# Router logits recast as split float32r matmuls on 16 rows, with a narrower evacuation and transpose, and a reordered stretch of the tensor engine's round

A Trainium2 kernel in raw Bass, reviewed for correctness before it was run.

## The reference

~~~python
import numpy as np
import jax
import jax.numpy as jnp
def _softmax(x, axis=-1):
    return jax.nn.softmax(x, axis=axis)
def _gelu(x):
    return jax.nn.gelu(x, approximate=True)
def _silu(x):
    return jax.nn.silu(x)
def _sigmoid(x):
    return jax.nn.sigmoid(x)
def _layernorm(x, axis=-1, eps=1e-05):
    m = jnp.mean(x, axis=axis, keepdims=True)
    v = jnp.var(x, axis=axis, keepdims=True)
    return (x - m) / jnp.sqrt(v + eps)
def _scatter_add(tgt, idx, src, axis=0):
    return tgt.at[idx].add(src)
def _segment_sum(src, seg, n):
    return jax.ops.segment_sum(src, seg, n)
kernel_name = 'mk_hybrid_d1_jaxref_r4_2a12a3'
def setup_inputs(seed: int=0):
    np.random.seed(seed)
    _w = jnp.asarray
    def _L0_attn_a_setup():
        import jax, jax.numpy as jnp
        import numpy as np
        B, T, HM = (2, 512, 256)
        HEADS = 16
        DK = HM // 2 // HEADS
        DV = HM // HEADS
        LOW_RANK = 16
        GATE_NORM = 16.0
        EPS = 1e-05
        def _ln(x, w, b):
            m = x.mean(-1, keepdims=True)
            v = ((x - m) ** 2).mean(-1, keepdims=True)
            return (x - m) * jax.lax.rsqrt(v + EPS) * w + b
        def _rms(x, w):
            return x * jax.lax.rsqrt((x * x).mean(-1, keepdims=True) + EPS) * w
        def _gla(q, k, v, gk):
            def step(S, inp):
                qt, kt, vt, gt = inp
                S = jnp.exp(gt)[..., None] * S + kt[..., None] * vt[..., None, :]
                return (S, jnp.einsum('bhk,bhkv->bhv', qt, S))
            xs = tuple((jnp.moveaxis(a, 1, 0) for a in (q, k, v, gk)))
            S0 = jnp.zeros((q.shape[0], q.shape[2], q.shape[3], v.shape[3]), q.dtype)
            _, o = jax.lax.scan(step, S0, xs)
            return jnp.moveaxis(o, 0, 1)
        key = jax.random.key(seed)
        ks = jax.random.split(key, 12)
        def p(k, shape, s=0.02):
            return jax.random.normal(k, shape, jnp.float32) * s
        return dict(x=jax.random.normal(ks[0], (B, T, HM), jnp.float32), ln_w=jnp.ones((HM,), jnp.float32), ln_b=jnp.zeros((HM,), jnp.float32), Wq=p(ks[1], (HM, HEADS * DK)), Wk=p(ks[2], (HM, HEADS * DK)), Wv=p(ks[3], (HM, HEADS * DV)), gk_w1=p(ks[4], (HM, LOW_RANK)), gk_w2=p(ks[5], (LOW_RANK, HEADS * DK)), gk_b2=jnp.zeros((HEADS * DK,), jnp.float32), Wg=p(ks[6], (HM, HEADS * DV)), rms_w=jnp.ones((DV,), jnp.float32), Wo=p(ks[7], (HEADS * DV, HM)), W1=p(ks[8], (HM, 2 * HM)), b1=jnp.zeros((2 * HM,), jnp.float32), W2=p(ks[9], (2 * HM, HM)), b2=jnp.zeros((HM,), jnp.float32))
    _L0_attn_a_in = _L0_attn_a_setup()
    def _L0_attn_b_setup():
        import jax, jax.numpy as jnp
        import numpy as np
        key = jax.random.key(seed)
        ks = jax.random.split(key, 6)
        B_, S, D, N = (8, 1024, 256, 16)
        return {'x': jax.random.normal(ks[0], (B_, S, D), dtype=jnp.float32), 'A': jax.random.normal(ks[1], (N, N), dtype=jnp.float32), 'B': jax.random.normal(ks[2], (D, N), dtype=jnp.float32), 'C': jax.random.normal(ks[3], (N, D), dtype=jnp.float32), 'W_out': jax.random.normal(ks[4], (D, D), dtype=jnp.float32) * 0.02, 'b_out': jax.random.normal(ks[5], (D,), dtype=jnp.float32) * 0.02}
    _L0_attn_b_in = _L0_attn_b_setup()
    def _L0_ffn_setup():
        import jax, jax.numpy as jnp
        import numpy as np
        K_TOP = 2
        key = jax.random.key(seed)
        k1, k2, k3 = jax.random.split(key, 3)
        B, S, H, E = (4, 512, 256, 8)
        hidden_states = jax.random.normal(k1, (B, S, H), dtype=jnp.float32)
        router_w = jax.random.normal(k2, (E, H), dtype=jnp.float32) * 0.02
        expert_weights = jax.random.normal(k3, (E, H, H), dtype=jnp.float32) * 0.02
        return {'hidden_states': hidden_states, 'router_w': router_w, 'expert_weights': expert_weights}
    _L0_ffn_in = _L0_ffn_setup()
    _d = {'L0_attn_a_x': _L0_attn_a_in['x'], 'L0_attn_a_ln_w': _L0_attn_a_in['ln_w'], 'L0_attn_a_ln_b': _L0_attn_a_in['ln_b'], 'L0_attn_a_Wq': _L0_attn_a_in['Wq'], 'L0_attn_a_Wk': _L0_attn_a_in['Wk'], 'L0_attn_a_Wv': _L0_attn_a_in['Wv'], 'L0_attn_a_gk_w1': _L0_attn_a_in['gk_w1'], 'L0_attn_a_gk_w2': _L0_attn_a_in['gk_w2'], 'L0_attn_a_gk_b2': _L0_attn_a_in['gk_b2'], 'L0_attn_a_Wg': _L0_attn_a_in['Wg'], 'L0_attn_a_rms_w': _L0_attn_a_in['rms_w'], 'L0_attn_a_Wo': _L0_attn_a_in['Wo'], 'L0_attn_a_W1': _L0_attn_a_in['W1'], 'L0_attn_a_b1': _L0_attn_a_in['b1'], 'L0_attn_a_W2': _L0_attn_a_in['W2'], 'L0_attn_a_b2': _L0_attn_a_in['b2'], 'L0_attn_b_A': _L0_attn_b_in['A'], 'L0_attn_b_B': _L0_attn_b_in['B'], 'L0_attn_b_C': _L0_attn_b_in['C'], 'L0_attn_b_W_out': _L0_attn_b_in['W_out'], 'L0_attn_b_b_out': _L0_attn_b_in['b_out'], 'L0_ffn_router_w': _L0_ffn_in['router_w'], 'L0_ffn_expert_weights': _L0_ffn_in['expert_weights']}
    _x0 = _d['L0_attn_a_x']
    _d['L0_attn_a_x'] = jax.random.normal(jax.random.fold_in(jax.random.key(seed), 1), (8, 1024, 256), dtype=_x0.dtype)
    del _x0
    return _d
def reference(L0_attn_a_x, L0_attn_a_ln_w, L0_attn_a_ln_b, L0_attn_a_Wq, L0_attn_a_Wk, L0_attn_a_Wv, L0_attn_a_gk_w1, L0_attn_a_gk_w2, L0_attn_a_gk_b2, L0_attn_a_Wg, L0_attn_a_rms_w, L0_attn_a_Wo, L0_attn_a_W1, L0_attn_a_b1, L0_attn_a_W2, L0_attn_a_b2, L0_attn_b_A, L0_attn_b_B, L0_attn_b_C, L0_attn_b_W_out, L0_attn_b_b_out, L0_ffn_router_w, L0_ffn_expert_weights):
    def _L0_attn_a_ref(x, ln_w, ln_b, Wq, Wk, Wv, gk_w1, gk_w2, gk_b2, Wg, rms_w, Wo, W1, b1, W2, b2):
        import jax, jax.numpy as jnp
        import numpy as np
        B, T, HM = (2, 512, 256)
        HEADS = 16
        DK = HM // 2 // HEADS
        DV = HM // HEADS
        LOW_RANK = 16
        GATE_NORM = 16.0
        EPS = 1e-05
        def _ln(x, w, b):
            m = x.mean(-1, keepdims=True)
            v = ((x - m) ** 2).mean(-1, keepdims=True)
            return (x - m) * jax.lax.rsqrt(v + EPS) * w + b
        def _rms(x, w):
            return x * jax.lax.rsqrt((x * x).mean(-1, keepdims=True) + EPS) * w
        def _gla(q, k, v, gk):
            def step(S, inp):
                qt, kt, vt, gt = inp
                S = jnp.exp(gt)[..., None] * S + kt[..., None] * vt[..., None, :]
                return (S, jnp.einsum('bhk,bhkv->bhv', qt, S))
            xs = tuple((jnp.moveaxis(a, 1, 0) for a in (q, k, v, gk)))
            S0 = jnp.zeros((q.shape[0], q.shape[2], q.shape[3], v.shape[3]), q.dtype)
            _, o = jax.lax.scan(step, S0, xs)
            return jnp.moveaxis(o, 0, 1)
        Bb, Tt, _ = x.shape
        h = _ln(x, ln_w, ln_b)
        q = (h @ Wq).reshape(Bb, Tt, HEADS, DK)
        k = (h @ Wk).reshape(Bb, Tt, HEADS, DK)
        v = (h @ Wv).reshape(Bb, Tt, HEADS, DV)
        gk = jax.nn.log_sigmoid(h @ gk_w1 @ gk_w2 + gk_b2) / GATE_NORM
        gk = gk.reshape(Bb, Tt, HEADS, DK)
        o = _gla(q * DK ** (-0.5), k, v, gk)
        g = (h @ Wg).reshape(Bb, Tt, HEADS, DV)
        o = _rms(o, rms_w) * (g * jax.nn.sigmoid(g))
        x = x + o.reshape(Bb, Tt, HEADS * DV) @ Wo
        h2 = _ln(x, ln_w, ln_b)
        return x + jax.nn.gelu(h2 @ W1 + b1, approximate=False) @ W2 + b2
    def _L0_attn_b_ref(x, A, B, C, W_out, b_out):
        import jax, jax.numpy as jnp
        import numpy as np
        xB = jnp.einsum('bsd,dn->sbn', x, B)
        h0 = jnp.zeros((x.shape[0], A.shape[0]), dtype=x.dtype)
        def step(h, xb_t):
            h = jnp.tanh(xb_t + h @ A.T)
            return (h, h)
        _, hs = jax.lax.scan(step, h0, xB)
        y = jnp.einsum('sbn,nd->bsd', hs, C)
        return y @ W_out.T + b_out
    def _L0_ffn_ref(hidden_states, router_w, expert_weights):
        import jax, jax.numpy as jnp
        import numpy as np
        K_TOP = 2
        B, S, H = hidden_states.shape
        x = hidden_states.reshape(-1, H)
        logits = x @ router_w.T
        probs = jax.nn.softmax(logits, axis=-1)
        topk_vals, topk_idx = jax.lax.top_k(probs, K_TOP)
        topk_w = topk_vals / (topk_vals.sum(-1, keepdims=True) + 1e-06)
        expert_out = jnp.einsum('nh,eho->eno', x, expert_weights)
        combined = jnp.take_along_axis(expert_out.transpose(1, 0, 2), topk_idx[:, :, None], axis=1)
        combined = combined.transpose(1, 0, 2)
        remap_bias = jnp.take_along_axis(probs, topk_idx, axis=1).T[:, :, None]
        weights = topk_w.T[:, :, None]
        out = ((combined + remap_bias) * weights).sum(axis=0)
        return out.reshape(B, S, H)
    x = L0_attn_a_x
    x = x + _L0_attn_a_ref(_layernorm(x, axis=-1), L0_attn_a_ln_w, L0_attn_a_ln_b, L0_attn_a_Wq, L0_attn_a_Wk, L0_attn_a_Wv, L0_attn_a_gk_w1, L0_attn_a_gk_w2, L0_attn_a_gk_b2, L0_attn_a_Wg, L0_attn_a_rms_w, L0_attn_a_Wo, L0_attn_a_W1, L0_attn_a_b1, L0_attn_a_W2, L0_attn_a_b2)
    x = x + _L0_ffn_ref(_layernorm(x, axis=-1), L0_ffn_router_w, L0_ffn_expert_weights)
    x = x + _L0_attn_b_ref(_layernorm(x, axis=-1), L0_attn_b_A, L0_attn_b_B, L0_attn_b_C, L0_attn_b_W_out, L0_attn_b_b_out)
    x = x + _L0_ffn_ref(_layernorm(x, axis=-1), L0_ffn_router_w, L0_ffn_expert_weights)
    return x
_drawn_inputs = setup_inputs
def setup_inputs(seed=0):
    import zlib
    import numpy as np
    out = dict(_drawn_inputs(seed))
    spreads = {'L0_attn_a_ln_w': (1.0, 0.2),
     'L0_attn_a_ln_b': (0.0, 0.303),
     'L0_attn_a_gk_b2': (0.0, 0.8),
     'L0_attn_a_rms_w': (1.0, 0.6),
     'L0_attn_a_b1': (0.0, 0.1),
     'L0_attn_a_b2': (0.0, 0.1)}
    factors = {'L0_attn_a_gk_w1': 8.0, 'L0_attn_a_gk_w2': 8.0, 'L0_attn_b_b_out': 4.831}
    for name, (base, spread) in spreads.items():
        noise = np.random.default_rng([zlib.crc32(name.encode()), seed]).standard_normal(out[name].shape)
        drawn = base * np.exp(spread * noise) if base else spread * noise
        out[name] = jnp.asarray(drawn.astype(out[name].dtype))
    for name, factor in factors.items():
        out[name] = (out[name] * factor).astype(out[name].dtype)
    return out
~~~

## The kernel before

This version passed the check below.

Parts that the change does not touch are left out, as marked.

~~~python
from contextlib import ExitStack
import concourse.bass as bass
import numpy as np
from concourse import mybir
F32 = mybir.dt.float32
F32R = mybir.dt.float32r
U32 = mybir.dt.uint32
ALU = mybir.AluOpType
ACT = mybir.ActivationFunctionType
AX = mybir.AxisListType
P = 128
B, T, D = 8, 1024, 256
TS = 32
ROUNDS = T // TS
TOK = B * TS
TILES = TOK // P
BQ = B // TILES
KC = D // P
HEADS, DK, DV = 16, 8, 16
HQ = 4
J = HEADS // HQ
RANK = 16
GATE_NORM = 16.0
FF = 512
FB = FF // P
E, TOPK = 8, 2
N = 16
NP = 128
NB = 3 * N
ROW_LEAD, ROW_REST = 64, 96
EPS = 1e-5
TOPK_EPS = 1e-6
QSCALE = float(DK) ** -0.5
MID = TS // 2 - 1
GMAX = 80.0 * GATE_NORM
PAIRS = E // 2
ROUTED = 32
GROUPS = TILES * PAIRS
VECTOR_GROUPS = TILES * (PAIRS - 1)
STAGES = 8
SKEW = STAGES - 1
PEELED = STAGES
BANK = {"Y0": 3, "Z": 2, "QK": 6, "VG0": 2, "VG1": 0, "KT": 6, "SD": 0, "O": 4, "OG": 7, "WO": 7, "Y1": 6, "F1A": 3,
    "F1B": 6, "F2": 6, "T1": 2, "L1": 1, "G1_0": 7, "G1_1": 2, "G1_2": 3, "G1_3": 1, "G1_4": 7, "G1_5": 6, "G1_6": 0,
    "G1_7": 7, "TR": 3, "RB": 5, "RO": 4, "T2": 0, "L2": 0, "G2_0": 2, "G2_1": 1, "G2_2": 7, "G2_3": 3, "G2_4": 2, "G2_5": 1,
    "G2_6": 0, "G2_7": 6}
BANK_ORDER = {
# ... lines 48 to 63 left out
C_ID, C_CAUSAL, C_HEAD, C_BLOCK, C_IOTA, C_RESET = 0, 128, 160, 164, 228, 236
C_PART = C_RESET + TOK
C_END = C_PART + 3
# ... lines 67 to 80 left out
def build(nc, x, wts, out):
    ctx = ExitStack()
    with ctx:
        def sb(name, shape, dt=F32):
            return ctx.enter_context(nc.sbuf_tensor(name, shape, dt))
        sems = {}
        def sem(name):
            if name not in sems:
                sems[name] = ctx.enter_context(nc.semaphore(name))
# ... lines 90 to 103 left out
        bin_, aT = sb("bin_", [P, KC, NP]), sb("aT", [P, NP], F32R)
        cT, woutT, cw = sb("cT", [P, KC, NB]), sb("woutT", [P, KC, D]), sb("cw", [P, D], F32R)
        mhalf, one = sb("mhalf", [P, TILES * HEADS]), sb("one", [P, TILES])
        W_Q, W_K, W_VG, W_O, W_1, W_2 = (0, KC * P, 2 * KC * P, 2 * KC * P + KC * 2 * D,
                                         2 * KC * P + KC * 3 * D, 2 * KC * P + KC * 3 * D + KC * FF)
        W_END = W_2 + FB * D
        wa = sb("wa", [P, 2, W_END], F32R)
        we = sb("we", [P, 2, KC * E * D], F32R)
        wz = sb("wz", [P, 2, KC, P], F32R)
        rw = sb("rw", [P, KC, ROUTED])
        def wcols(base, part, c, width, at, n):
            o = base + c * width + at
            return wa[:, part, o:o + n]
        xin = sb("xin", [P, TILES, D])
        st_a, mv_a, ra = sb("st_a", [P, TILES, 6]), sb("mv_a", [P, TILES, 2]), sb("ra", [P, 7, TILES])
        y0, nrm = sb("y0", [P, TILES, D]), sb("nrm", [P, 2, TILES])
        hTs = sb("hTs", [P, 2, KC, TOK], F32R)
        zb, ge, glog, gcum, grel = (sb(n, [P, TOK]) for n in ("zb", "ge", "glog", "gcum", "grel"))
        eq, ek = sb("eq", [P, B, TS]), sb("ek", [P, B, TS])
# ... lines 123 to 128 left out
        vrow = nc.dram_tensor("vrow", (B, TS, D), F32, kind="Internal").ap()
        arow = nc.dram_tensor("arow", (B, TS, HQ, J * TS), F32, kind="Internal").ap()
# ... lines 131 to 174 left out
        ps = ctx.enter_context(nc.psum_tensor("ps", [P, 8, 512], F32))
        SD = BANK["SD"]
# ... lines 177 to 180 left out
            return vtok[:, i, :].rearrange("p (h j v) -> p j h v", j=J, h=HQ)
        def bt(ap):
            return ap.rearrange("p (b t) -> p b t", t=TS)
        def raw(base, n):
            return stage[:, base:base + n]
        gate_weights = [(w1T[:], wts["gk_w1T"]), (w2g[:], wts["gk_w2"])]
        early_sync = [(raw(W_Q, KC * P), wts["Wq"]), (raw(W_VG, KC * 2 * D), wts["Wvg"])]
        early_scalar = [(raw(W_K, KC * P), wts["Wk"]), (cst[:], wts["consts"]), (lnw[:], wts["ln_w"]), (lnb[:], wts["ln_b"]),
                        (b2g[:], wts["gk_b2"])]
        late_sync = [(raw(W_1, KC * FF), wts["W1"]), (rw[:, :, 0:E], wts["router_w"]), (b1[:], wts["b1"])]
        late_sync += [(cT[:, :, n * N:(n + 1) * N], wts["C"]) for n in range(3)]
        late_sync += [(bin_[:, :, n * N:(n + 1) * N], wts["Bin"]) for n in range(3)]
        late_scalar = [(rmsw[:], wts["rms_w"]), (raw(W_O, KC * D), wts["Wo"]), (raw(W_2, FB * D), wts["W2"]),
                       (woutT[:], wts["W_out"]), (b2[:], wts["b2"]), (bout[:], wts["b_out"])]
        LEAD = {w: n + 1 for n, w in enumerate(("gate", "early", "recurrence_out", "late", "experts0", "experts"))}
        REST = {w: n + 1 for n, w in enumerate(("gate", "early", "scaled_out", "late", "recurrence", "experts0", "experts"))}
        recurrence_weights = [(a_raw[m * N:(m + 1) * N, n * N:(n + 1) * N], wts["A"]) for m in range(3) for n in range(3)]
        X_FIRST = 16 * TILES * (BQ - 1)
        GATE, EARLY, LATE = (16 * len(w) for w in (gate_weights, early_sync + early_scalar, late_sync + late_scalar))
        A_LOADED = 16 * len(recurrence_weights)
# ... lines 201 to 244 left out
        def _(sp):
# ... lines 246 to 268 left out
            def body(it):
                c0, c2, c7 = (cnt(it, k) for k in (0, 2, 7))
                if live(it, 2):
# ... lines 272 to 276 left out
                    sp.dma_start(vrow.rearrange("(i q) s c -> (q s) i c", q=BQ), vtok[:]).then_inc(sem("v_out"), 16)
                    sp.wait_ge(sem("pads_zero"), 1)
                    sp.wait_ge(sem("v_out"), written)
                    spread_v()
                    masked, kept = value(sp, 2 * c2), value(sp, c2 * 16)
                    sp.wait_ge(sem("pads_zero"), 1)
                    sp.wait_ge(sem("att"), masked)
                    sp.dma_start(arow.rearrange("(i q) s h c -> (q s) i (h c)", q=BQ), att[:].rearrange("p i h c -> p i (h c)")).then_inc(sem("att_out"), 16)
                    sp.wait_ge(sem("pads_zero"), 1)
                    sp.wait_ge(sem("att_out"), kept)
                    spread_scores()
# ... lines 288 to 290 left out
                if isinstance(it, int) and it == 1:
                    for dst, src in late_sync[6:]:
                        sp.dma_start(dst, src).then_inc(sem("late"), 16)
                    for dst, src in recurrence_weights:
                        sp.dma_start(dst, src).then_inc(sem("a_loaded"), 16)
                if isinstance(it, int) and it == 2:
                    sp.wait_ge(sem("weights_rest"), REST["late"])
                    sp.dma_start(stage[:].rearrange("p (c e d) -> p c e d", c=KC, e=E), wts["experts"]).then_inc(sem("experts"), 16)
                if live(it, 2) and not (isinstance(it, int) and it == 2):
                    sp.wait_ge(sem("res"), past(c2 - 1))
# ... lines 301 to 305 left out
            sp.wait_ge(sem("stored"), 16 * TILES * ROUNDS)
        @block.gpsimd
        def _(pool):
            g = nc.gpsimd
            g.memset(mhalf[:], -0.5)
            g.memset(one[:], 1.0)
            g.memset(bin_[:, :, NB:NP], 0.0)
            g.memset(aT[:].bitcast(F32), 0.0)
            g.memset(cw[:].bitcast(F32), 0.0)
            g.memset(rw[:], 0.0)
            g.memset(hs[0:ROW_LEAD].bitcast(F32), 0.0)
            g.memset(elast[:], 0.0).then_inc(sem("zeros"), 1)
            pool.wait_ge(sem("zeros"), 1)
            g.memset(hs[ROW_LEAD:P].bitcast(F32), 1.0).then_inc(sem("zeros"), 1)
            pool.wait_ge(sem("zeros"), 2)
            g.memset(state[:], 0.0).then_inc(sem("pads_zero"), 1)
            pool.wait_ge(sem("pads_zero"), 1)
            pool.wait_ge(sem("spread_zero"), 1)
            def rstd(mv, buf, name, count, shift=False):
                g.tensor_scalar(buf[:, 0, :], mv[:, :, 1], EPS, 1.0, ALU.add, ALU.mult).then_inc(sem(f"var_{name}"), 1)
                pool.wait_ge(sem(f"var_{name}"), count)
                g.tensor_tensor(buf[:, 1, :], buf[:, 0, :], mhalf[:, 0:TILES], ALU.pow).then_inc(sem(f"rstd_{name}"), 1)
                if shift:
                    pool.wait_ge(sem(f"rstd_{name}"), count)
                    g.tensor_tensor(buf[:, 0, :], buf[:, 1, :], mv[:, :, 0], ALU.mult).then_inc(sem(f"mr_{name}"), 1)
                    target = value(pool, count)
                    pool.wait_ge(sem("pads_zero"), 1)
                    pool.wait_ge(sem(f"mr_{name}"), target)
                    g.tensor_scalar(buf[:, 2, :], buf[:, 0, :], -1.0, 1.0, ALU.mult, ALU.mult).then_inc(sem(f"shift_{name}"), 1)
            def inner_rstd(count):
                STEPS = 4
# ... lines 337 to 341 left out
                target = value(pool, (count - 1) * STEPS + 2)
                pool.wait_ge(sem("pads_zero"), 1)
                pool.wait_ge(sem("inner_step"), target)
                g.tensor_scalar(ra[:, 4, :], ra[:, 3, :], EPS, 1.0, ALU.add, ALU.mult).then_inc(sem("inner_step"), 1)
                pool.wait_ge(sem("inner_step"), past((count - 1) * STEPS + 3))
                g.tensor_tensor(ra[:, 5, :], ra[:, 4, :], mhalf[:, 0:TILES], ALU.pow).then_inc(sem("inner_step"), 1)
                pool.wait_ge(sem("inner_step"), past(count * STEPS))
                g.tensor_tensor(ra[:, 6, :], ra[:, 5, :], ra[:, 1, :], ALU.mult).then_inc(sem("rstd_inner"), 1)
            def start_acc(m, i, count):
                g.tensor_tensor(m.part[:, i, 0, :], m.part[:, i, 0, :], m.part[:, i, 1, :], ALU.add).then_inc(sem(f"part{m.s}"), 1)
                pool.wait_ge(sem(f"part{m.s}"), past((count - 1) * TILES + i + 1))
                g.tensor_tensor(m.acc[:, i, :], m.x[:, i, :], m.part[:, i, 0, :], ALU.add).then_inc(sem(f"acc_start{m.s}"), 1)
            def keep_norm(count):
# ... lines 355 to 362 left out
            def body(it):
# ... lines 364 to 422 left out
                if live(it, 2):
                    target = value(pool, c2)
                    pool.wait_ge(sem("pads_zero"), 1)
                    pool.wait_ge(sem("oss"), target)
                    g.tensor_scalar(omean[:], oss[:], 1.0 / DV, EPS, ALU.mult, ALU.add).then_inc(sem("omean"), 1)
                if live(it, 4):
                    pool.wait_ge(sem("scaled1"), c4 * 2 * TILES)
# ... lines 430 to 437 left out
                if live(it, 4):
                    target = value(pool, c4)
                    pool.wait_ge(sem("pads_zero"), 1)
                    pool.wait_ge(sem("mv_r"), target)
                    rstd(mv_r, rr, "r", c4, True)
            rounds(pool, body)
        @block.scalar
        def _(act):
            a = nc.scalar
            load_first(act, xin, 1, "x_loaded")
            for dst, src in gate_weights:
                act.dma_start(dst, src).then_inc(sem("gate"), 16)
            for dst, src in early_scalar:
                act.dma_start(dst, src).then_inc(sem("early"), 16)
            a.preload_act_table_set("natural_log_exp_and_others")
            act.wait_ge(sem("weights_psum"), 1)
            a.activation(wz[:, 0], ps[:, 1, 0:D].rearrange("p (c n) -> p c n", c=KC), ACT.Copy).then_inc(sem("weights_lead"), 1)
            act.wait_ge(sem("early"), EARLY)
            a.activation(wa[:, 0, 0:W_O], raw(0, W_O), ACT.Copy).then_inc(sem("weights_lead"), 1)
            act.wait_ge(sem("pads_zero"), 1)
            def split_late():
                act.wait_ge(sem("weights_psum"), 2)
                act.wait_ge(sem("a_loaded"), A_LOADED)
                act.wait_ge(sem("late"), LATE)
                a.activation(a_lead, a_raw, ACT.Copy)
                a.activation(cw[ROW_LEAD:ROW_LEAD + 1, :], bout[ROW_LEAD:ROW_LEAD + 1, :], ACT.Copy)
                a.activation(bout_lead, bout[ROW_REST:ROW_REST + 1, :], ACT.Copy)
                a.activation(cw_lead, ps[0:NB, BANK["RB"], 0:D], ACT.Copy).then_inc(sem("weights_lead"), 1)
                act.wait_ge(sem("weights_rest"), REST["scaled_out"])
                a.activation(wa[:, 0, W_O:W_END], raw(W_O, W_END - W_O), ACT.Copy).then_inc(sem("weights_lead"), 1)
            def split_experts(c):
                cols = slice(c * E * D, (c + 1) * E * D)
                act.wait_ge(sem("experts"), 16)
                a.activation(we[:, 0, cols], stage[:, cols], ACT.Copy).then_inc(sem("weights_lead"), 1)
            def state_of(k, count):
                act.wait_ge(sem("rnn_mm"), past((count - 1) * TS + k + 1))
                a.activation(h_lead[:], ps[0:NB, BANK["RB"], k * B:(k + 1) * B], ACT.Tanh)
                a.activation(h_whole, ps[0:NB, BANK["RB"], k * B:(k + 1) * B], ACT.Tanh).then_inc(sem("rnn_tanh"), 1)
            def normed(dst, src, r, i):
                return a.activation(dst[:, i, :], src[:, i, :], ACT.Identity, bias=r[:, 2, i:i + 1], scale=r[:, 1, i:i + 1])
            def affine(bank, name, c):
                a.activation(ps[:, bank, c * TOK:(c + 1) * TOK], ps[:, bank, c * TOK:(c + 1) * TOK], ACT.Identity,
                             bias=lnb[:, c:c + 1], scale=lnw[:, c:c + 1]).then_inc(sem(name), 1)
            def scaled(m, i, bank):
                a.activation(m.part[:, i, 0, :], ps[:, bank, 0:D], ACT.Identity, bias=m.bias[:, i:i + 1], scale=m.coef[:, i, 0:1]).then_inc(sem(f"scaled{m.s}"), 1)
            def scaled_second(m, i, bank):
                a.activation(m.part[:, i, 1, :], ps[:, bank, D:2 * D], ACT.Identity, scale=m.coef[:, i, 1:2]).then_inc(sem(f"scaled{m.s}"), 1)
            def gate_and_values(i, bank, count):
                act.wait_ge(sem(f"VG{i}"), count)
                a.activation(th[:, i, :], ps[:, bank, D:2 * D], ACT.Tanh, scale=0.5)
                a.activation(by_head(i), ps[:, bank, 0:D].rearrange("p (j h v) -> p j h v", j=J, h=HQ), ACT.Copy).then_inc(sem(f"vt{i}"), 1)
            def read_out(j):
                o = TOK + TILES * HQ * DV
# ... lines 491 to 506 left out
            def body(it):
# ... lines 508 to 566 left out
                if live(it, 5):
                    act.wait_ge(sem("T1"), c5)
                    a.activation(m1.yT[:, 0], by_chunk("T1"), ACT.Copy).then_inc(sem("lead1"), 1)
                if live(it, 2):
                    if filling(it) and it > 2:
                        a.preload_act_table_set("natural_log_exp_and_others")
                    act.wait_ge(sem("Y0"), c2)
                    affine(BANK["Y0"], "hT", 0)
                if live(it, 6):
                    state_of(8, c6)
                if live(it, 2):
                    affine(BANK["Y0"], "hT", 1)
                if live(it, 6):
                    state_of(9, c6)
                if live(it, 5):
                    act.wait_ge(sem("LT1"), c5)
                    a.activation(m1.y[:, 0, :], ps[:, BANK["L1"], 0:TOK], ACT.Copy).then_inc(sem("lT1"), 1)
                if live(it, 7):
                    act.wait_ge(sem("T2"), c7)
                    a.activation(m2.yT[:, 0], by_chunk("T2"), ACT.Copy).then_inc(sem("lead2"), 1)
                if live(it, 2):
                    act.wait_ge(sem("hT"), KC * c2)
                    a.activation(hTs[:, 0], by_chunk("Y0"), ACT.Copy).then_inc(sem("hT0"), 1)
                if live(it, 6):
                    state_of(10, c6)
                if live(it, 5):
# ... lines 593 to 597 left out
                if live(it, 5):
                    act.wait_ge(sem("moe1"), past((c5 - 1) * GROUPS + 1))
                    act.wait_ge(sem("coef1"), c5)
                    scaled(m1, 0, BANK["G1_0"])
# ... lines 602 to 609 left out
                if live(it, 4):
                    affine(BANK["Y1"], "h2T", 1)
                    act.wait_ge(sem("h2T"), KC * c4)
                    a.activation(h2Ts[:, 0], by_chunk("Y1"), ACT.Copy).then_inc(sem("h2T0"), 1)
                if live(it, 6):
                    state_of(15, c6)
                if live(it, 3):
                    act.wait_ge(sem("O11"), c3)
                    a.activation(osq[:], ps[:, BANK["O"], :].rearrange("p (h v) -> p h v", v=DV), ACT.Square).then_inc(sem("osq"), 1)
                if live(it, 7):
                    act.wait_ge(sem("LT2"), c7)
                    a.activation(m2.y[:, 0, :], ps[:, BANK["L2"], 0:TOK], ACT.Copy).then_inc(sem("lT2"), 1)
                if live(it, 6):
                    state_of(16, c6)
                if live(it, 5):
                    act.wait_ge(sem("moe1"), past((c5 - 1) * GROUPS + 5))
                    scaled(m1, 1, BANK["G1_4"])
                if live(it, 6):
                    state_of(17, c6)
                if live(it, 7):
                    act.wait_ge(sem("sub2"), c7)
# ... lines 631 to 683 left out
                if live(it, 4):
                    act.wait_ge(sem("gT"), FB * c4)
                    a.activation(gTs[:, 0], gT[:], ACT.Copy).then_inc(sem("gT0"), 1)
                if live(it, 5):
                    act.wait_ge(sem("shift_r"), c5)
# ... lines 689 to 706 left out
        def _(dve):
            v = nc.vector
            v.memset(vx[:], 0.0).then_inc(sem("spread_zero"), 1)
            dve.wait_ge(sem("spread_zero"), 1)
            dve.wait_ge(sem("pads_zero"), 1)
            def split_early():
                dve.wait_ge(sem("weights_lead"), LEAD["gate"])
                v.tensor_tensor(wz[:, 1], ps[:, 1, 0:D].rearrange("p (c n) -> p c n", c=KC), wz[:, 0].bitcast(F32), ALU.subtract).then_inc(sem("weights_rest"), 1)
                dve.wait_ge(sem("weights_lead"), LEAD["early"])
                v.tensor_tensor(wa[:, 1, 0:W_O], raw(0, W_O), wa[:, 0, 0:W_O].bitcast(F32), ALU.subtract).then_inc(sem("weights_rest"), 1)
            def scale_out():
                dve.wait_ge(sem("late"), LATE)
                v.tensor_scalar(raw(W_O, KC * D), raw(W_O, KC * D), rmsw[:], 0.5, ALU.mult, ALU.mult).then_inc(sem("weights_rest"), 1)
            def split_late():
                dve.wait_ge(sem("weights_lead"), LEAD["late"])
                v.tensor_tensor(wa[:, 1, W_O:W_END], raw(W_O, W_END - W_O), wa[:, 0, W_O:W_END].bitcast(F32), ALU.subtract).then_inc(sem("weights_rest"), 1)
            def split_recurrence():
                dve.wait_ge(sem("weights_lead"), LEAD["recurrence_out"])
                dve.wait_ge(sem("a_loaded"), A_LOADED)
                v.tensor_scalar(a_signed, a_lead.bitcast(F32), lead_sign, None, ALU.mult).then_inc(sem("signed"), 1)
                v.tensor_scalar(cw_signed, cw_lead.bitcast(F32), lead_sign, None, ALU.mult).then_inc(sem("signed"), 1)
                dve.wait_ge(sem("signed"), 2)
                v.tensor_tensor(cw[ROW_REST:ROW_REST + 1, :], bout[ROW_REST:ROW_REST + 1, :], bout_lead.bitcast(F32), ALU.subtract)
                v.scalar_tensor_tensor(aT[0:NB, 0:NB], a_raw, whole_sign, a_signed, ALU.mult, ALU.add)
                v.scalar_tensor_tensor(cw[0:NB, :], ps[0:NB, BANK["RB"], 0:D], whole_sign, cw_signed, ALU.mult, ALU.add).then_inc(sem("weights_rest"), 1)
            def split_state(k, count):
                dve.wait_ge(sem("rnn_tanh"), past((count - 1) * TS + k + 1))
                if k == 0:
                    dve.wait_ge(sem("RO"), past(count - 1))
                v.scalar_tensor_tensor(hs[0:NB, :, k], h_whole, keeps_rest, h_lead[:].bitcast(F32), ALU.mult, ALU.subtract).then_inc(sem("rnn_h"), 1)
            def split_experts(c):
                cols = slice(c * E * D, (c + 1) * E * D)
                dve.wait_ge(sem("weights_lead"), LEAD["experts" if c else "experts0"])
                v.tensor_tensor(we[:, 1, cols], stage[:, cols], we[:, 0, cols].bitcast(F32), ALU.subtract).then_inc(sem("weights_rest"), 1)
            def stats(src, st, name):
                for i in range(TILES):
                    ins = v.bn_stats(st[:, i, :], src[:, i, :])
                ins.then_inc(sem(f"st_{name}"), 1)
            def moments(st, mv, name, count):
                target = value(dve, count)
                dve.wait_ge(sem("pads_zero"), 1)
                dve.wait_ge(sem(f"st_{name}"), target)
                for i in range(TILES):
                    ins = v.bn_aggr(mv[:, i, :], st[:, i, :])
                ins.then_inc(sem(f"mv_{name}"), 1)
            def normed(dst, src, mean, scale, i):
                return v.tensor_scalar(dst[:, i, :], src[:, i, :], mean[:, i:i + 1], scale[:, i:i + 1], ALU.subtract, ALU.mult)
            def combine(m, k, half, bank, count):
                i, pr = k // PAIRS, k % PAIRS
                before = (count - 1) * VECTOR_GROUPS + i * (PAIRS - 1) + pr - 1
                e = 2 * pr + half
                if e > 2:
                    dve.wait_ge(sem(f"acc{m.s}"), past(before * 2 + half))
                v.scalar_tensor_tensor(m.acc[:, i, :], ps[:, bank, half * D:(half + 1) * D], m.coef[:, i, e:e + 1],
                                            m.acc[:, i, :], ALU.mult, ALU.add).then_inc(sem(f"acc{m.s}"), 1)
            WEIGH = 8
            def top_two(m, bank, count):
                pieces = ps[:, bank, TOK:2 * TOK].rearrange("p (i s w) -> p i s w", i=TILES, w=ROUTED)[:, :, :, 0:E]
                v.tensor_reduce(m.lg, pieces.rearrange("p i s e -> p i e s"), AX.X, ALU.add).then_inc(sem(f"lg{m.s}"), 1)
                target = value(dve, count)
                dve.wait_ge(sem("pads_zero"), 1)
                dve.wait_ge(sem(f"lg{m.s}"), target)
                for i in range(TILES):
                    ins = v.max(m.mx[:, i, :], m.lg[:, i, :])
                ins.then_inc(sem(f"mx{m.s}"), 1)
            def below_top(m, count):
                target = value(dve, count)
                dve.wait_ge(sem("pads_zero"), 1)
                dve.wait_ge(sem(f"mx{m.s}"), target)
                for i in range(TILES):
                    ins = v.max_index(m.ix[:, i, :], m.mx[:, i, :], m.lg[:, i, :])
                v.tensor_tensor(m.sub[:], m.lm[:, :, 0:E + TOPK], m.mx[:, :, 0:1].broadcast_to([P, TILES, E + TOPK]),
                                     ALU.subtract).then_inc(sem(f"sub{m.s}"), 1)
            def denominators(m, count):
                v.tensor_copy(m.ixf[:], m.ix[:, :, 0:TOPK]).then_inc(sem(f"weigh{m.s}"), 1)
                v.tensor_reduce(m.dens[:, 0, :], m.p[:, :, 0:E], AX.X, ALU.add)
                v.tensor_tensor(m.two[:], m.p[:, :, E], m.p[:, :, E + 1], ALU.add).then_inc(sem(f"weigh{m.s}"), 1)
                dve.wait_ge(sem(f"weigh{m.s}"), past((count - 1) * WEIGH + 1))
                slots = [P, TOPK, TILES, E]
                v.tensor_tensor(m.oh[:], iota.unsqueeze(1).unsqueeze(1).broadcast_to(slots),
                                     m.ixf[:].rearrange("p i k -> p k i").unsqueeze(3).broadcast_to(slots), ALU.is_equal).then_inc(sem(f"weigh{m.s}"), 1)
                dve.wait_ge(sem(f"weigh{m.s}"), past((count - 1) * WEIGH + 2))
                v.scalar_tensor_tensor(m.dens[:, 1, :], m.dens[:, 0, :], TOPK_EPS, m.two[:], ALU.mult, ALU.add).then_inc(sem(f"weigh{m.s}"), 1)
                dve.wait_ge(sem(f"weigh{m.s}"), past((count - 1) * WEIGH + 4))
                v.reciprocal(m.invs[:], m.dens[:]).then_inc(sem(f"weigh{m.s}"), 1)
# ... lines 792 to 810 left out
            def body(it):
# ... lines 812 to 1058 left out
                if live(it, 4):
                    dve.wait_ge(sem("moe1"), past((c4 - 1) * GROUPS + 7))
                    combine(m1, 6, 0, BANK["G1_6"], c4)
                    combine(m1, 6, 1, BANK["G1_6"], c4)
                if live(it, 5):
                    split_state(21, c5)
                if live(it, 4):
                    dve.wait_ge(sem("moe1"), c4 * GROUPS)
                    combine(m1, 7, 0, BANK["G1_7"], c4)
                if live(it, 1):
                    dve.wait_ge(sem("gcum"), c1)
                    v.tensor_tensor(bt(grel[:]), bt(gcum[:]), bt(gcum[:])[:, :, MID:MID + 1].broadcast_to([P, B, TS]), ALU.subtract).then_inc(sem("grel"), 1)
                if live(it, 4):
                    combine(m1, 7, 1, BANK["G1_7"], c4)
# ... lines 1073 to 1083 left out
        def _(pe):
# ... lines 1085 to 1087 left out
                ins = t.matmul(ps[:, 1, c * P:(c + 1) * P], w1T[:, c * P:(c + 1) * P], w2g[:], start=True, stop=True)
            ins.then_inc(sem("weights_psum"), 1)
            pe.wait_ge(sem("pads_zero"), 1)
            pe.wait_ge(sem("early"), EARLY)
            def recurrence_out():
                pe.wait_ge(sem("late"), LATE)
                for c in range(KC):
                    ins = t.matmul(ps[0:NB, BANK["RB"], 0:D], cT[:, c, :], woutT[:, c, :], start=(c == 0), stop=(c == KC - 1))
                ins.then_inc(sem("weights_psum"), 1)
            def product(dst, left, right, chunks):
                n = 0
                for c in range(chunks):
                    for lp, rp in ((0, 0), (0, 1), (1, 0)):
                        n += 1
                        ins = t.matmul(dst, left(lp, c), right(rp, c), start=(n == 1), stop=(n == 3 * chunks))
                return ins
            def transposed(dst_bank, src, tiles=TILES):
                for c in range(KC):
                    for i in range(TILES):
                        ins = t.transpose(ps[:, dst_bank, c * TOK + i * P:c * TOK + (i + 1) * P], src[:, i, c * P:(c + 1) * P], ident)
                return ins
            def moe(m, k, bank):
                i, pr = k // PAIRS, k % PAIRS
                right = lambda p, c: we[:, p, c * E * D + pr * 2 * D:c * E * D + (pr + 1) * 2 * D]
                return product(ps[:, bank, :], lambda p, c: m.yT[:, p, c, i * P:(i + 1) * P], right, KC)
            def recur(k):
                return t.matmul(ps[0:NP, BANK["RB"], k * B:(k + 1) * B], aT[:],
                                hs[:, :, (k - 1) % TS], start=False, stop=True, skip_group_check=True)
            def step(k, count):
                if k:
                    pe.wait_ge(sem("rnn_h"), past((count - 1) * TS + k))
                recur(k).then_inc(sem("rnn_mm"), 1)
            def logits(m, bank):
                for part in range(2):
                    for c in range(KC):
                        g = part * KC + c
                        ins = t.matmul(ps[ROUTED * g:ROUTED * (g + 1), bank, 0:TOK], rw[:, c, :], m.yT[:, part, c, :].bitcast(F32),
                                       start=True, stop=True, skip_group_check=True)
                return ins
            def logits_by_token(m, bank):
                for i in range(TILES):
                    ins = t.transpose(ps[:, bank, TOK + i * P:TOK + (i + 1) * P], m.y[:, 0, i * P:(i + 1) * P], ident)
                return ins
            def scores(i):
                for q in range(BQ):
                    b = i * BQ + q
                    for j in range(J):
                        r = slice(32 * j, 32 * j + 32)
                        ins = t.matmul(ps[32 * q:32 * q + 32, SD + j, i * P:(i + 1) * P], kt[r, b * TS:(b + 1) * TS],
                                       qx[r, :, b, :], start=True, stop=True)
                return ins
# ... lines 1139 to 1147 left out
            def state_update(i):
# ... lines 1149 to 1154 left out
                return ins
            def attend(i, first):
                for j in range(J):
                    for q in range(BQ):
# ... lines 1159 to 1163 left out
            def body(it):
# ... lines 1165 to 1358 left out
                if live(it, 4):
                    pe.wait_ge(sem("yT1"), c4)
                    for name, count in readers(it, "L1"):
                        pe.wait_ge(sem(name), count)
                    logits(m1, BANK["L1"]).then_inc(sem("LT1"), 1)
                if live(it, 5):
                    step(9, c5)
                if live(it, 4):
                    pe.wait_ge(sem("yT1"), c4)
                    if isinstance(it, int) and it == 4:
                        pe.wait_ge(sem("weights_rest"), REST["experts"])
                    for name, count in readers(it, "G1_0"):
                        pe.wait_ge(sem(name), count)
                    moe(m1, 0, BANK["G1_0"]).then_inc(sem("moe1"), 1)
                    pe.wait_ge(sem("lT1"), c4)
                    logits_by_token(m1, BANK["L1"]).then_inc(sem("L1"), 1)
                if live(it, 5):
                    step(10, c5)
                if live(it, 4):
                    for name, count in readers(it, "G1_1"):
                        pe.wait_ge(sem(name), count)
                    moe(m1, 1, BANK["G1_1"]).then_inc(sem("moe1"), 1)
                if live(it, 5):
                    step(11, c5)
                if live(it, 4):
                    for name, count in readers(it, "G1_2"):
                        pe.wait_ge(sem(name), count)
                    moe(m1, 2, BANK["G1_2"]).then_inc(sem("moe1"), 1)
                if live(it, 5):
                    step(12, c5)
                if live(it, 4):
                    for name, count in readers(it, "G1_3"):
                        pe.wait_ge(sem(name), count)
                    moe(m1, 3, BANK["G1_3"]).then_inc(sem("moe1"), 1)
                if live(it, 5):
                    step(13, c5)
                if live(it, 3):
                    pe.wait_ge(sem("y1"), TILES * c3)
                    for name, count in readers(it, "Y1"):
                        pe.wait_ge(sem(name), count)
                    transposed(BANK["Y1"], y1).then_inc(sem("Y1"), 1)
                if live(it, 2):
                    pe.wait_ge(sem("att_spread"), c2 * 16 * HQ)
                    pe.wait_ge(sem("v_spread"), c2 * 16 * HQ)
                    pe.wait_ge(sem("inter"), 2 * c2)
                    attend(0, isinstance(it, int) and it == 2)
                if live(it, 5):
                    step(14, c5)
                if live(it, 6):
                    pe.wait_ge(sem("yT2"), c6)
                    for name, count in readers(it, "L2"):
                        pe.wait_ge(sem(name), count)
                    logits(m2, BANK["L2"]).then_inc(sem("LT2"), 1)
                if live(it, 2):
                    attend(1, False).then_inc(sem("O11"), 1)
                if live(it, 5):
                    step(15, c5)
                if live(it, 4):
                    for name, count in readers(it, "G1_4"):
                        pe.wait_ge(sem(name), count)
                    moe(m1, 4, BANK["G1_4"]).then_inc(sem("moe1"), 1)
                if live(it, 5):
                    step(16, c5)
                if live(it, 6):
                    pe.wait_ge(sem("lT2"), c6)
                    logits_by_token(m2, BANK["L2"]).then_inc(sem("L2"), 1)
                if live(it, 1):
                    if isinstance(it, int) and it == 1:
                        pe.wait_ge(sem("weights_rest"), REST["early"])
                    pe.wait_ge(sem("hTs"), c1)
                    for name, count in readers(it, "Z"):
                        pe.wait_ge(sem(name), count)
                    product(ps[:, BANK["Z"], 0:TOK], lambda p, c: wz[:, p, c, :], lambda p, c: hTs[:, p, c, :], KC).then_inc(sem("Z"), 1)
                if live(it, 5):
                    step(17, c5)
                if live(it, 4):
                    for name, count in readers(it, "G1_5"):
                        pe.wait_ge(sem(name), count)
                    moe(m1, 5, BANK["G1_5"]).then_inc(sem("moe1"), 1)
                if live(it, 5):
                    step(18, c5)
                if live(it, 4):
                    for name, count in readers(it, "G1_6"):
                        pe.wait_ge(sem(name), count)
                    moe(m1, 6, BANK["G1_6"]).then_inc(sem("moe1"), 1)
                if live(it, 5):
                    step(19, c5)
# ... lines 1446 to 1453 left out
                if live(it, 4):
                    for name, count in readers(it, "G1_7"):
                        pe.wait_ge(sem(name), count)
                    moe(m1, 7, BANK["G1_7"]).then_inc(sem("moe1"), 1)
            rounds(pe, body)
def kernel(**inputs):
# ... lines 1460 to 1483 left out
    drams = {k[3:]: nc.dram_tensor(k, v.shape, _mybir.dt.from_np(v.dtype), kind="ExternalInput").ap() for k, v in arrays.items()}
    out = nc.dram_tensor("out", (B, T, D), _mybir.dt.float32, kind="ExternalOutput").ap()
# ... lines 1486 to 1490 left out
~~~

## The change

The router product drops its four fp32 matmuls into separate 32-partition quadrants. The router weight is split once into a float32r lead and a rest, placed side by side as 16 stationary columns. Four float32r matmuls, over two activation parts and two chunks, accumulate into 16 PSUM rows, so the copy, the transposes and the reduction all shrink. On the tensor engine, `attend(1)` moves ahead of recurrence step 14, and the fifth expert product is cut in two around step 15, so that matmul work fills the recurrence's waits.

~~~diff
--- before.py
+++ after.py
@@ -33,9 +33,9 @@
 QSCALE = float(DK) ** -0.5
 MID = TS // 2 - 1
 GMAX = 80.0 * GATE_NORM
 PAIRS = E // 2
-ROUTED = 32
+ROUTED = 2 * E
 GROUPS = TILES * PAIRS
 VECTOR_GROUPS = TILES * (PAIRS - 1)
 STAGES = 8
 SKEW = STAGES - 1
@@ -109,9 +109,9 @@
         W_END = W_2 + FB * D
         wa = sb("wa", [P, 2, W_END], F32R)
         we = sb("we", [P, 2, KC * E * D], F32R)
         wz = sb("wz", [P, 2, KC, P], F32R)
-        rw = sb("rw", [P, KC, ROUTED])
+        rw, rws = sb("rw", [P, KC, E]), sb("rws", [P, KC, ROUTED], F32R)
         def wcols(base, part, c, width, at, n):
             o = base + c * width + at
             return wa[:, part, o:o + n]
         xin = sb("xin", [P, TILES, D])
@@ -186,9 +186,9 @@
         gate_weights = [(w1T[:], wts["gk_w1T"]), (w2g[:], wts["gk_w2"])]
         early_sync = [(raw(W_Q, KC * P), wts["Wq"]), (raw(W_VG, KC * 2 * D), wts["Wvg"])]
         early_scalar = [(raw(W_K, KC * P), wts["Wk"]), (cst[:], wts["consts"]), (lnw[:], wts["ln_w"]), (lnb[:], wts["ln_b"]),
                         (b2g[:], wts["gk_b2"])]
-        late_sync = [(raw(W_1, KC * FF), wts["W1"]), (rw[:, :, 0:E], wts["router_w"]), (b1[:], wts["b1"])]
+        late_sync = [(raw(W_1, KC * FF), wts["W1"]), (rw[:], wts["router_w"]), (b1[:], wts["b1"])]
         late_sync += [(cT[:, :, n * N:(n + 1) * N], wts["C"]) for n in range(3)]
         late_sync += [(bin_[:, :, n * N:(n + 1) * N], wts["Bin"]) for n in range(3)]
         late_scalar = [(rmsw[:], wts["rms_w"]), (raw(W_O, KC * D), wts["Wo"]), (raw(W_2, FB * D), wts["W2"]),
                        (woutT[:], wts["W_out"]), (b2[:], wts["b2"]), (bout[:], wts["b_out"])]
@@ -311,9 +311,8 @@
             g.memset(one[:], 1.0)
             g.memset(bin_[:, :, NB:NP], 0.0)
             g.memset(aT[:].bitcast(F32), 0.0)
             g.memset(cw[:].bitcast(F32), 0.0)
-            g.memset(rw[:], 0.0)
             g.memset(hs[0:ROW_LEAD].bitcast(F32), 0.0)
             g.memset(elast[:], 0.0).then_inc(sem("zeros"), 1)
             pool.wait_ge(sem("zeros"), 1)
             g.memset(hs[ROW_LEAD:P].bitcast(F32), 1.0).then_inc(sem("zeros"), 1)
@@ -458,8 +457,9 @@
             def split_late():
                 act.wait_ge(sem("weights_psum"), 2)
                 act.wait_ge(sem("a_loaded"), A_LOADED)
                 act.wait_ge(sem("late"), LATE)
+                a.activation(rws[:, :, 0:E], rw[:], ACT.Copy)
                 a.activation(a_lead, a_raw, ACT.Copy)
                 a.activation(cw[ROW_LEAD:ROW_LEAD + 1, :], bout[ROW_LEAD:ROW_LEAD + 1, :], ACT.Copy)
                 a.activation(bout_lead, bout[ROW_REST:ROW_REST + 1, :], ACT.Copy)
                 a.activation(cw_lead, ps[0:NB, BANK["RB"], 0:D], ACT.Copy).then_inc(sem("weights_lead"), 1)
@@ -579,9 +579,9 @@
                 if live(it, 6):
                     state_of(9, c6)
                 if live(it, 5):
                     act.wait_ge(sem("LT1"), c5)
-                    a.activation(m1.y[:, 0, :], ps[:, BANK["L1"], 0:TOK], ACT.Copy).then_inc(sem("lT1"), 1)
+                    a.activation(m1.y[0:ROUTED, 0, :], ps[0:ROUTED, BANK["L1"], 0:TOK], ACT.Copy).then_inc(sem("lT1"), 1)
                 if live(it, 7):
                     act.wait_ge(sem("T2"), c7)
                     a.activation(m2.yT[:, 0], by_chunk("T2"), ACT.Copy).then_inc(sem("lead2"), 1)
                 if live(it, 2):
@@ -617,9 +617,9 @@
                     act.wait_ge(sem("O11"), c3)
                     a.activation(osq[:], ps[:, BANK["O"], :].rearrange("p (h v) -> p h v", v=DV), ACT.Square).then_inc(sem("osq"), 1)
                 if live(it, 7):
                     act.wait_ge(sem("LT2"), c7)
-                    a.activation(m2.y[:, 0, :], ps[:, BANK["L2"], 0:TOK], ACT.Copy).then_inc(sem("lT2"), 1)
+                    a.activation(m2.y[0:ROUTED, 0, :], ps[0:ROUTED, BANK["L2"], 0:TOK], ACT.Copy).then_inc(sem("lT2"), 1)
                 if live(it, 6):
                     state_of(16, c6)
                 if live(it, 5):
                     act.wait_ge(sem("moe1"), past((c5 - 1) * GROUPS + 5))
@@ -718,8 +718,9 @@
                 dve.wait_ge(sem("late"), LATE)
                 v.tensor_scalar(raw(W_O, KC * D), raw(W_O, KC * D), rmsw[:], 0.5, ALU.mult, ALU.mult).then_inc(sem("weights_rest"), 1)
             def split_late():
                 dve.wait_ge(sem("weights_lead"), LEAD["late"])
+                v.tensor_tensor(rws[:, :, E:ROUTED], rw[:], rws[:, :, 0:E].bitcast(F32), ALU.subtract)
                 v.tensor_tensor(wa[:, 1, W_O:W_END], raw(W_O, W_END - W_O), wa[:, 0, W_O:W_END].bitcast(F32), ALU.subtract).then_inc(sem("weights_rest"), 1)
             def split_recurrence():
                 dve.wait_ge(sem("weights_lead"), LEAD["recurrence_out"])
                 dve.wait_ge(sem("a_loaded"), A_LOADED)
@@ -760,10 +761,10 @@
                 v.scalar_tensor_tensor(m.acc[:, i, :], ps[:, bank, half * D:(half + 1) * D], m.coef[:, i, e:e + 1],
                                             m.acc[:, i, :], ALU.mult, ALU.add).then_inc(sem(f"acc{m.s}"), 1)
             WEIGH = 8
             def top_two(m, bank, count):
-                pieces = ps[:, bank, TOK:2 * TOK].rearrange("p (i s w) -> p i s w", i=TILES, w=ROUTED)[:, :, :, 0:E]
-                v.tensor_reduce(m.lg, pieces.rearrange("p i s e -> p i e s"), AX.X, ALU.add).then_inc(sem(f"lg{m.s}"), 1)
+                pieces = ps[:, bank, TOK:TOK + TILES * ROUTED].rearrange("p (i s e) -> p i e s", i=TILES, e=E)
+                v.tensor_reduce(m.lg, pieces, AX.X, ALU.add).then_inc(sem(f"lg{m.s}"), 1)
                 target = value(dve, count)
                 dve.wait_ge(sem("pads_zero"), 1)
                 dve.wait_ge(sem(f"lg{m.s}"), target)
                 for i in range(TILES):
@@ -1093,41 +1094,39 @@
                 pe.wait_ge(sem("late"), LATE)
                 for c in range(KC):
                     ins = t.matmul(ps[0:NB, BANK["RB"], 0:D], cT[:, c, :], woutT[:, c, :], start=(c == 0), stop=(c == KC - 1))
                 ins.then_inc(sem("weights_psum"), 1)
-            def product(dst, left, right, chunks):
-                n = 0
-                for c in range(chunks):
-                    for lp, rp in ((0, 0), (0, 1), (1, 0)):
-                        n += 1
-                        ins = t.matmul(dst, left(lp, c), right(rp, c), start=(n == 1), stop=(n == 3 * chunks))
+            def product(dst, left, right, chunks, begin=0, end=None):
+                terms = [(c, lp, rp) for c in range(chunks) for lp, rp in ((0, 0), (0, 1), (1, 0))]
+                for n, (c, lp, rp) in list(enumerate(terms))[begin:end]:
+                    ins = t.matmul(dst, left(lp, c), right(rp, c), start=(n == 0), stop=(n == 3 * chunks - 1))
                 return ins
             def transposed(dst_bank, src, tiles=TILES):
                 for c in range(KC):
                     for i in range(TILES):
                         ins = t.transpose(ps[:, dst_bank, c * TOK + i * P:c * TOK + (i + 1) * P], src[:, i, c * P:(c + 1) * P], ident)
                 return ins
-            def moe(m, k, bank):
+            def moe(m, k, bank, begin=0, end=None):
                 i, pr = k // PAIRS, k % PAIRS
                 right = lambda p, c: we[:, p, c * E * D + pr * 2 * D:c * E * D + (pr + 1) * 2 * D]
-                return product(ps[:, bank, :], lambda p, c: m.yT[:, p, c, i * P:(i + 1) * P], right, KC)
+                return product(ps[:, bank, :], lambda p, c: m.yT[:, p, c, i * P:(i + 1) * P], right, KC, begin, end)
             def recur(k):
                 return t.matmul(ps[0:NP, BANK["RB"], k * B:(k + 1) * B], aT[:],
                                 hs[:, :, (k - 1) % TS], start=False, stop=True, skip_group_check=True)
             def step(k, count):
                 if k:
                     pe.wait_ge(sem("rnn_h"), past((count - 1) * TS + k))
                 recur(k).then_inc(sem("rnn_mm"), 1)
             def logits(m, bank):
+                n = 0
                 for part in range(2):
                     for c in range(KC):
-                        g = part * KC + c
-                        ins = t.matmul(ps[ROUTED * g:ROUTED * (g + 1), bank, 0:TOK], rw[:, c, :], m.yT[:, part, c, :].bitcast(F32),
-                                       start=True, stop=True, skip_group_check=True)
+                        n += 1
+                        ins = t.matmul(ps[0:ROUTED, bank, 0:TOK], rws[:, c, :], m.yT[:, part, c, :], start=(n == 1), stop=(n == 2 * KC))
                 return ins
             def logits_by_token(m, bank):
                 for i in range(TILES):
-                    ins = t.transpose(ps[:, bank, TOK + i * P:TOK + (i + 1) * P], m.y[:, 0, i * P:(i + 1) * P], ident)
+                    ins = t.transpose(ps[:, bank, TOK + i * ROUTED:TOK + (i + 1) * ROUTED], m.y[0:ROUTED, 0, i * P:(i + 1) * P], ident[0:ROUTED, 0:ROUTED])
                 return ins
             def scores(i):
                 for q in range(BQ):
                     b = i * BQ + q
@@ -1369,9 +1368,11 @@
                         pe.wait_ge(sem("weights_rest"), REST["experts"])
                     for name, count in readers(it, "G1_0"):
                         pe.wait_ge(sem(name), count)
                     moe(m1, 0, BANK["G1_0"]).then_inc(sem("moe1"), 1)
-                    pe.wait_ge(sem("lT1"), c4)
+                    target = value(pe, c4)
+                    pe.wait_ge(sem("pads_zero"), 1)
+                    pe.wait_ge(sem("lT1"), target)
                     logits_by_token(m1, BANK["L1"]).then_inc(sem("L1"), 1)
                 if live(it, 5):
                     step(10, c5)
                 if live(it, 4):
@@ -1401,27 +1402,31 @@
                     pe.wait_ge(sem("att_spread"), c2 * 16 * HQ)
                     pe.wait_ge(sem("v_spread"), c2 * 16 * HQ)
                     pe.wait_ge(sem("inter"), 2 * c2)
                     attend(0, isinstance(it, int) and it == 2)
+                if live(it, 2):
+                    attend(1, False).then_inc(sem("O11"), 1)
                 if live(it, 5):
                     step(14, c5)
                 if live(it, 6):
                     pe.wait_ge(sem("yT2"), c6)
                     for name, count in readers(it, "L2"):
                         pe.wait_ge(sem(name), count)
                     logits(m2, BANK["L2"]).then_inc(sem("LT2"), 1)
-                if live(it, 2):
-                    attend(1, False).then_inc(sem("O11"), 1)
+                if live(it, 4):
+                    for name, count in readers(it, "G1_4"):
+                        pe.wait_ge(sem(name), count)
+                    moe(m1, 4, BANK["G1_4"], 0, 2)
                 if live(it, 5):
                     step(15, c5)
                 if live(it, 4):
-                    for name, count in readers(it, "G1_4"):
-                        pe.wait_ge(sem(name), count)
-                    moe(m1, 4, BANK["G1_4"]).then_inc(sem("moe1"), 1)
+                    moe(m1, 4, BANK["G1_4"], 2).then_inc(sem("moe1"), 1)
                 if live(it, 5):
                     step(16, c5)
                 if live(it, 6):
-                    pe.wait_ge(sem("lT2"), c6)
+                    target = value(pe, c6)
+                    pe.wait_ge(sem("pads_zero"), 1)
+                    pe.wait_ge(sem("lT2"), target)
                     logits_by_token(m2, BANK["L2"]).then_inc(sem("L2"), 1)
                 if live(it, 1):
                     if isinstance(it, int) and it == 1:
                         pe.wait_ge(sem("weights_rest"), REST["early"])
~~~

## The check

The check is the build for the chip, then a run in the instruction-level simulator with its race detector on. The run must end, and the outputs must be finite and agree with the reference within bounds. The ways it can end:

A. it passes
B. a data race: two accesses to the same memory (SBUF, PSUM or DRAM) that nothing orders, a PSUM bank conflict among them
C. a semaphore race: a wait that different increments can meet, or an increment or clear that is not ordered with a wait and can change what the wait sees
D. deadlock or hang: instructions wait on each other for ever, whether the build finds the cycle, the simulator stops, or the run times out
E. NaN or inf turns up in an output or on the way
F. wrong values: finite, but they differ from the reference by more than the check allows
G. a read of memory that was never written or still holds another tile's data, or an access out of bounds
H. the build refuses the kernel: no space, an operand or instruction that the hardware rules do not allow, or a check of the builder such as low-precision accumulation
I. the chip stops the program with an error

## The review, before the run

**New weight tile `rws`.**
- The lead half is written by ScalarE in `split_late`, after `act.wait_ge(sem("late"), LATE)`, which covers the DMA into `rw`.
- That activation carries no increment. Later ScalarE instructions raise `weights_lead` to 3 and then 4.
- VectorE waits for `LEAD["late"]` = 4 before it reads `rws[:, :, 0:E]`. `a_lead` already relies on a later increment from the same engine.
- The rest half is followed by the `wa` subtraction that raises `weights_rest` to 4.
- The first `logits` at it = 4 has no direct wait on `rws`; the visible `REST["experts"]` wait comes after it. Two routes should still cover it. The output projection reads the rest half of `wa[:, 1, W_O:W_END]`, so PE must already have waited for `REST["late"]`. `yT1` also needs the rest part of `yT`, which VectorE should produce after `split_late`. Both sit in omitted lines that the passing version needed.

**Removed memset.** `rw` is now exactly E wide and the DMA fills all of it. Nothing reads a pad column, and `rws` columns 0:8 and 8:16 are both written.

**Logits group.**
- `start=(n == 1)` and `stop=(n == 2 * KC)` give one group of four matmuls, with nothing issued between them.
- The output is 16 partitions from partition 0 and 256 columns, inside one bank. K = 128, and both operands are float32r.
- The least trusted place is M = 16 in float32r, since the visible float32r products are 128 wide. The Trainium skill's PSUM page says float32r forces the full column group. That rules out the old quadrant offsets, but not a narrow output starting at partition 0.

**Evacuation and transposes.**
- ScalarE copies `ps[0:ROUTED, …]` to `m.y[0:ROUTED, 0, :]`, and PE waits for `lT1` or `lT2` before transposing.
- Each transpose takes a [16,128] input with a [16,16] identity and gives [128,16]. It lands at TOK + 16i, so columns 256 to 287 are written.
- `top_two` reads exactly TOK:TOK+32 as (i, s, e) with s = 2. Lead and rest sit at offsets 0 and 8, matching the layout of `rws`. The reduction output is still [P, 2, 8].
- `m.y[:, 0, :]` was already scratch here, and writing fewer rows adds no reader.
- The rewritten waits keep the counts c4 and c6. The inserted `pads_zero` wait is already satisfied.

**Split expert product.**
- `product` numbers its terms 0 to 5. The pieces [0:2] and [2:6] set start only on term 0 and stop only on term 5.
- `moe1` still rises by eight per round.
- Step 15 writes bank 5 while the open group is in bank 7, so its flags cannot clear that group's bits.

**Deadlock from the earlier `readers(it, "G1_4")` wait.**
- Bank 7's preceding user is `G1_0`, read by `scaled` and `scaled_second` on ScalarE. PE now waits for those reads before step 15.
- A cycle needs one of the reads to follow `state_of(15)` in ScalarE's order. `scaled(m1, 0, …)` visibly precedes it.
- From `affine(BANK["Y1"], "h2T", 1)` through `scaled(m1, 1, …)` no second read of `G1_0` appears. That last call needs `moe1` at 5, hence bank 7 already rewritten. The second read must therefore also precede `state_of(15)`.
- PE iteration it pairs with ScalarE iteration it + 1 for both chains, so the comparison holds in every round.
- `coef1` was already required by ScalarE before that point.

**`attend(1)` moved.** Its waits (`att_spread`, `v_spread`, `inter` at 2·c2) precede `attend(0)` and cover both tiles. It writes bank 4, and no other use of bank 4 is crossed. `O11` fires earlier, which relaxes ScalarE's `osq`.

**Bank reuse.** Banks 1 and 0 are still guarded by `readers(it, "L1")` and `readers(it, "L2")`. The new footprint is a subset of the old one.

**Numerics.** All four lead and rest products are kept, so logits stay near fp32 accuracy. Top-two flips should be no likelier than those caused by upstream rounding.

Chances: A 86%, B 3%, C 1%, D 3%, E 0.5%, F 2%, G 0.5%, H 3.5%, I 0.5%.

Forecast: A.

## The result

The version passed the check. It also gave the right result on a Trainium2 chip.

## Which parts matter

Each of these was run through the same check:

- the change without its part at lines 621 to 765 (from `a.activation(m2.y[:, 0, :], ps[:, BANK["L2"], 0:TOK], ACT.Copy).then_i`) of the kernel before: read memory that it had not written, or went out of bounds ("RuntimeError: Attempt to read data for sbuf tensor rws (id: 28) accessed memory that's partially uninitialized")
- the change without its part at lines 1097 to 1125 (from `def product(dst, left, right, chunks):`) of the kernel before: was refused by the build ("AssertionError: matmul output partition dimension mismatch: expected 8 (lhsT free dimension), but got 16 /   line 1465, in _: rounds(pe, body) /   line 235, in rounds: body(it)")
- the change without its part at lines 1412 to 1423 (from `if live(it, 2):`) of the kernel before: failed with a data race ("PsumBankConflict: PSUM bank conflict (core 0): Activation READ(ps) and the earlier PE WRITE(ps) both use PSUM bank 4, partitions 0-31, and nothing orders them: the earlier instruction is PE instruction #185 and engine Activation is only synchronized with PE instructions through #172. Two engines may not access one 2048-byte PSUM bank within the same 32-partition quadrant at the same time, reads included and whether or not their bytes overlap (here partitions 0-31 on PE and 0-127 on Activation): the bank is one single-ported RAM per partition and the hard")

## Why

**The split router weight.** ScalarE writes columns 0:8 of `rws` in `split_late`, after `act.wait_ge(sem("late"), LATE)`, which covers the DMA into `rw`. That instruction carries no increment of its own. Two later ScalarE instructions raise `weights_lead` to 3 and 4, and VectorE waits for `LEAD["late"]`, which is 4, before it forms columns 8:16.

`logits` passes `rws[:, c, :]`, so all 16 columns are read. The run without the part at lines 621 to 765 stopped because `rws` was partially uninitialized. That part holds the VectorE subtraction, the only visible writer of columns 8:16. The same run also lacked the new `top_two` and the second narrow copy, but it stopped before saying anything about them.

The full change passed with the race detector on, so both writes come before the first `logits`. Which wait orders them is not settled, because part of the tensor engine's body is left out. Omitting either half on its own was not run.

**Shapes that must change together.** `rw` is now 8 columns wide and `ROUTED` is 16. The run that kept the old `logits` was refused by the build, which expected 8 output partitions and got 16. So the tile, the constant and the matmul depend on one another. The logits result takes partitions 0:16 and columns 0:256 of one bank. The two transposes fill columns 256 to 287, and `top_two` reads `TOK:TOK + TILES * ROUTED`, the same 32 columns, with lead and rest eight apart. A tile stride left at 128 in one of the two places would make `top_two` read columns that the transposes did not fill; not run.

**The group flags.** The four router matmuls form one group, with start on n = 1 and stop on n = 4. The split expert product numbers six terms, emits terms 0 and 1 and then 2 to 5, and sets start only on term 0. Step 15 runs between the pieces and writes bank 5, while the open group is in bank 7, so it cannot clear that group's bits. Numbering the second piece from zero would have set start again and lost the first two terms; not run.

**The moved `attend(1)`.** `attend(0)` stands directly before it and has already waited on `att_spread`, `v_spread` and `inter`. The move crosses only step 14 (bank 5) and the second block's logits (bank 0), so no other user of bank 4 is passed.

The run without the part at lines 1412 to 1423 keeps the old call beside the new one. `O11` then rises twice a round, and the first increment can let ScalarE's `osq` read start while the second copy still writes. The reported conflict in bank 4 fits this. It shows that the old call must go. It does not show that the new place or the split is needed.

**The earlier wait on bank 7.** In tensor-engine order, the wait `readers(it, "G1_4")` now precedes step 15. Since `moe(m1, 0, …)`, nothing visible has written bank 7, and ScalarE reads that product. `state_of(15)` waits for step 15, so a ScalarE read of that product placed after `state_of(15)` would close a cycle. `scaled(m1, 0, …)` stands before it. The second half's read is in lines left out, but it cannot follow `scaled(m1, 1, …)`, which needs bank 7 rewritten, and none is visible in between. The run ended, which agrees.

**Numerics.** All four products of lead and rest are summed, so no product of the split is dropped. The outputs agreed with the reference; the margin is not shown. The rewritten `lT1` and `lT2` waits keep their counts; what the added `pads_zero` wait does there was not run.

## On a chip

The result states that the version also gave the right output on a Trainium2 chip, so the 16-column float32r group and the narrow transposes are borne out there. The Trainium skill's page on PSUM says a collision between two engines takes both on one bank and quadrant at the same time, which depends on timing, so a correct chip run alone would not prove bank ordering; here that rests on the race detector's pass as well. How many chip runs were made, and the speed, are not shown.

## The review in hindsight

The forecast was right. The deciding steps were the count of `weights_lead` and `weights_rest` to 4 around `rws`, the match of columns 256 to 287 between the transposes and `top_two`, and the placing of ScalarE's `G1_0` reads before `state_of(15)` against the earlier `readers(it, "G1_4")` wait. The runs with a part left out agree on the points they touch: the rest half of `rws` must be written, and the widths go together.

One sentence went further than its support. The review says the forced full column group "rules out the old quadrant offsets". The page states only that float32r matmuls force that mask and that silicon cleared the written quadrants; it does not say an offset output is refused. No run tried one, and the forecast did not depend on it.

## What to carry to other kernels

When a tile is filled in pieces by different engines, match every column a matmul reads to a line that writes it; one missing piece here was an uninitialized read. When a producer is moved, check that the old call is gone and that its semaphore still rises once per round, because a duplicate can let the reader in during the second write. When an accumulation group is split around other work, check that start falls only on its first term and that no work between sets start in its bank and quadrants or writes its columns; here the work between uses another bank. When a wait moves ahead of a step in a cross-engine chain, check that the reads it waits for stand before the other engine's wait on that step.
